# A change to a kernel

A Trainium2 kernel in Tile. Each change is traced through the code before it is run; then its result is given, and at the end why.

## The inputs

From the reference program:

~~~python
kernel_name = 'mk_gps_d1_gnn_r16_e137e6'
~~~

The reference program's inputs, by name, type and shape:

~~~text
x: float32 [625, 512]
src: int32 [10625]
dst: int32 [10625]
edge_attr_512: float32 [10625, 512]
L0_gnn_path_coeffs: float32 [64]
L0_gnn_path_indices: int32 [64, 3]
L0_mix_W_qkv: float32 [512, 1536]
L0_mix_random_matrix: float32 [64, 32]
L0_mix_W_out: float32 [512, 512]
L0_mix_b_out: float32 [512]
L0_ffn_Wr: float32 [512, 64]
L0_ffn_sWg: float32 [2, 512, 512]
L0_ffn_sWu: float32 [2, 512, 512]
L0_ffn_sWd: float32 [2, 512, 512]
L0_ffn_Wg: float32 [64, 512, 512]
L0_ffn_Wu: float32 [64, 512, 512]
L0_ffn_Wd: float32 [64, 512, 512]
~~~

## The kernel

This version passes the check below. Parts that the changes do not touch are left out, as marked.

~~~python
from contextlib import ExitStack
import concourse.bass as bass
import concourse.tile as tile
from concourse import mybir
from concourse.masks import make_identity
from concourse._compat import with_exitstack
F32 = mybir.dt.float32
F32R = mybir.dt.float32r
BF16 = mybir.dt.bfloat16
I32 = mybir.dt.int32
AF = mybir.ActivationFunctionType
ALU = mybir.AluOpType
AX = mybir.AxisListType
PSUM = bass.MemoryType.PSUM
DRAM = bass.MemoryType.DRAM
DVE, SPE = mybir.EngineType.DVE, mybir.EngineType.SP
N, D, E = 625, 512, 10625
TN, NT = 125, 5
TE, NTE = 125, 85
NPATH, NSEG, U = 64, 16, 32
WT = 2
NW = (NTE + 1) // WT
T = 8
GROUPS = [(0, 5)] + [(t, T) for t in range(5, NTE, T)]
NG = len(GROUPS)
AHEAD_P = 2
# ... lines 27 to 33 stand in the diff
CLASSES = ((15, 125), (27, 96), (54, 64), (64, 32))
EPS = 1e-5
def slots_of(place):
    return next(c for p, c in CLASSES if place < p)
def windows(g):
    return [(0,), (1, 2), (3, 4)] if g == 0 else [(j, j + 1) for j in range(0, T, WT)]
def window_of(g):
    return (GROUPS[g][0] + 1) // WT
def node_tiles(g):
    t0, nt = GROUPS[g]
    lo = int(N * TE * t0 / E) - 20
    hi = int(N * TE * (t0 + nt) / E) + 20
    return [q for q in range(NT) if lo < (q + 1) * TN and hi >= q * TN]
@with_exitstack
def tile_gps(ctx: ExitStack, tc: tile.TileContext, x, src, dst, ea, pc, pi, wqkv, rmat, wout, bout,
             wr, swg, swu, swd, wg, wu, wd, out, dbg=None):
    nc = tc.nc
    const = ctx.enter_context(tc.tile_pool(name="const", bufs=1))
# ... lines 52 to 57 stand in the diff
    psR = pre.enter_context(tc.tile_pool(name="psR", bufs=2, space=PSUM))
    psT = pre.enter_context(tc.tile_pool(name="psT", bufs=4, space=PSUM))
    psA = pre.enter_context(tc.tile_pool(name="psA", bufs=2, space=PSUM))
    attc = ExitStack()
# ... lines 62 to 67 stand in the diff
    xn_d = dram.tile([N, D], F32, name="xn_d")
    hx_d = dram.tile([N, D + NX], F32, name="hx_d")
    eps = const.tile([128, 1], F32, name="eps")
    nc.vector.memset(eps, EPS)
    warm = const.tile([128, 1], F32, name="warm")
    nc.scalar.activation(warm, eps, AF.Sqrt)
    ei = gnn.tile([NTE, 2, TE], I32, tag="st_t", name="ei", bufs=2)
    for k, s in enumerate((src, dst)):
        nc.scalar.dma_start(ei[:, k, :], s.rearrange("(t p) -> t p", p=TE))
    xb = xpool.tile([TN, NT, D], F32, name="xb")
# ... lines 78 to 80 left out
    pint = xpool.tile([1, 3 * NPATH], I32, name="pint")
    ident = const.tile([128, 128], F32, name="ident")
    make_identity(nc, ident)
    iot = const.tile([128, 128], F32, name="iot")
    nc.gpsimd.iota(iot, pattern=[[1, 128]], base=0, channel_multiplier=0, allow_small_or_imprecise_dtypes=True)
    row_i = const.tile([128, 1], I32, name="row_i")
# ... lines 87 to 93 stand in the diff
        nc.gpsimd.memset(lohi[:, 1, t0:t0 + nt], float((qs[-1] + 1) * TN))
    ef = gnn.tile([NTE, 2, TE], F32, tag="ot_t", name="ef", bufs=1)
    nc.vector.tensor_copy(ef, ei)
    t = tp([TE, 2, NTE])
    for k in range(2):
        nc.tensor.transpose(t[:, k, :], ef[:, k, :], ident[:NTE, :NTE])
    srcT = xpool.tile([TE, NTE], I32, name="srcT")
    nc.vector.tensor_copy(srcT, t[:, 0, :])
    dstT = xpool.tile([TE, NTE], F32, name="dstT")
    nc.vector.tensor_copy(dstT, t[:, 1, :])
    tb = tp([128, NW])
    nc.tensor.matmul(tb[:, 0:1], ones[0:1, :], dstT[0:1, 0:1], start=True, stop=True)
    nc.tensor.matmul(tb[:, 1:NW], ones[0:1, :], dstT[0:1, 1:NTE:WT], start=True, stop=True)
    ea_t, x1_t = {}, {}
    def load_ea(g):
        t0, nt = GROUPS[g]
        a = ring.tile([128, T, D], F32, tag="ring", name="ea_t")
        ea_t[g] = a
        nc.sync.dma_start(a[:TE, 0:nt, :], ea[t0 * TE:(t0 + nt) * TE, :].rearrange("(t p) d -> p t d", p=TE))
    def load_x1(g, rows=None):
        t0, nt = GROUPS[g]
        b = ring.tile([128, T, D], F32, tag="ring", name="x1_t")
        x1_t[g] = b
        for i in range(nt):
            nc.gpsimd.indirect_dma_start(out=b[:TE, i, :], out_offset=None, in_=xn_d if rows is None else rows,
# ... lines 119 to 122 left out
    base = xpool.tile([128, NW], F32, name="base")
    nc.vector.tensor_copy(base, tb)
    relf = xpool.tile([TE, NTE], F32, name="rel")
    nc.vector.tensor_tensor(relf[:, 0:1], dstT[:, 0:1], base[:TE, 0:1], op=ALU.subtract)
    nc.vector.tensor_tensor(relf[:, 1:].rearrange("p (w r) -> p w r", r=WT),
                            dstT[:, 1:].rearrange("p (w r) -> p w r", r=WT),
                            base[:TE, 1:].unsqueeze(2).to_broadcast([TE, NW - 1, WT]), op=ALU.subtract)
    bad, bad2 = lohi[:, 2, :], lohi[:, 3, :]
    nc.vector.tensor_tensor(bad, dstT, lohi[:, 0, :], op=ALU.is_lt)
    nc.vector.tensor_tensor(bad2, dstT, lohi[:, 1, :], op=ALU.is_ge)
    nc.vector.tensor_tensor(bad, bad, bad2, op=ALU.add)
    nc.vector.scalar_tensor_tensor(bad, relf, 0.0, bad, op0=ALU.is_lt, op1=ALU.add)
    nc.vector.scalar_tensor_tensor(bad, relf, float(U), bad, op0=ALU.is_ge, op1=ALU.add)
    nbad = xpool.tile([TE, 1], F32, name="nbad")
    nc.vector.tensor_reduce(nbad, bad, axis=AX.X, op=ALU.add)
    t = tp([128, 1])
    nc.tensor.matmul(t, ones[:TE, :], nbad, start=True, stop=True)
    slow = const.tile([128, 1], F32, name="slow")
    nc.vector.tensor_single_scalar(slow, t, 0.0, op=ALU.is_gt)
    slow_i = xpool.tile([1, 1], I32, name="slow_i")
    nc.vector.tensor_copy(slow_i, slow[0:1, :])
    mv = const.tile([TN, NT, 2], F32, name="mv")
    rs = const.tile([TN, NT], F32, name="rs")
    def stats(q):
        st = work.tile([TN, 6], F32, name="st")
# ... lines 148 to 150 left out
    def normed(dst_ap, q):
        nc.vector.reciprocal(rs[:, q:q + 1], rs[:, q:q + 1])
        nc.vector.tensor_scalar(dst_ap, xb[:, q, :], mv[:, q, 0:1], rs[:, q:q + 1], op0=ALU.subtract, op1=ALU.mult)
    xn_all = ring.tile([128, T, D], F32, tag="ring", name="xn_all")
# ... lines 155 to 162 left out
    off = xpool.tile([1, 3 * NPATH], I32, name="off")
    nc.vector.tensor_single_scalar(off, pint, 5, op=ALU.logical_shift_left)
    n0 = GROUPS[0][1]
    mv0 = const.tile([TE, n0, 2], F32, name="mv0")
    rs0 = const.tile([TE, n0, 2], F32, name="rs0")
    def norm_rows(i):
        nc.vector.reciprocal(rs0[:, i, 0:1], rs0[:, i, 0:1])
        nc.vector.scalar_tensor_tensor(rs0[:, i, 1:2], mv0[:, i, 0:1], -1.0, rs0[:, i, 0:1], op0=ALU.mult,
                                       op1=ALU.mult)
        nc.scalar.activation(x1_t[0][:TE, i, :], x1_t[0][:TE, i, :], AF.Identity, bias=rs0[:, i, 1:2],
                             scale=rs0[:, i, 0:1])
    for i in range(n0):
        st = work.tile([TN, 6], F32, name="st")
        nc.vector.bn_stats(st, x1_t[0][:TE, i, :])
        nc.vector.bn_aggr(mv0[:, i, :], st)
        nc.scalar.activation(rs0[:, i, 0:1], mv0[:, i, 1:2], AF.Sqrt, bias=eps[:TE, :])
# ... lines 179 to 181 left out
    def path_regs(b):
        _, regs = nc.values_load_multi_w_load_instructions(
            off[0:1, 3 * PB * b:3 * PB * (b + 1)], engines=[DVE], min_val=0, max_val=480,
            skip_runtime_bounds_check_because="path indices name one of 16 segments")
        return regs
    pcol = xpool.tile([128, 3], I32, name="pcol")
# ... lines 188 to 194 stand in the diff
        for h in range(2):
            nc.sync.dma_start(pcol[h * 64:(h + 1) * 64, :], pi)
            nc.sync.dma_start(ccol[h * 64:(h + 1) * 64, :], pc.rearrange("(p o) -> p o", o=1))
            nc.sync.dma_start(rr[h * 64:(h + 1) * 64, h * 32:(h + 1) * 32], rmat)
        nc.sync.dma_start(bo, bout.rearrange("(o d) -> o d", o=1).to_broadcast([TN, D]))
        nc.sync.dma_start(wr_s, wr.rearrange("(k p) e -> p k e", p=128))
    row = const.tile([128, 1], F32, name="row")
# ... lines 202 to 213 stand in the diff
        nc.vector.tensor_single_scalar(r32_i[:, 0:1], row_i, 31, op=ALU.bitwise_and)
        nc.vector.tensor_single_scalar(r32_i[:, 1:2], row_i, 5, op=ALU.arith_shift_right)
        nc.vector.tensor_copy(r32, r32_i)
        nc.vector.tensor_scalar(blk4, iot[:, 0:4], r32[:, 1:2], None, op0=ALU.is_equal)
    def constants_2():
        for g in range(NG):
            nw = len(windows(g))
            tmp = work.tile([128, 4], F32, name="tmp4")
            nc.vector.tensor_tensor(tmp[:, :nw], base[:, window_of(g):window_of(g) + nw], blk4[:, :nw], op=ALU.mult)
            nc.vector.tensor_reduce(nodeid[:, g:g + 1], tmp[:, :nw], axis=AX.X, op=ALU.add)
        nc.vector.tensor_scalar(nodeid, nodeid, r32[:, 0:1], None, op0=ALU.add)
        pf = const.tile([128, 3], F32, name="pf")
        nc.vector.tensor_copy(pf, pcol)
        nc.vector.memset(wps, 0.0)
        for h in range(2):
            s = slice(h * 64, (h + 1) * 64)
            nc.vector.tensor_scalar(wps[s, :, h], iot[s, 0:NSEG], pf[s, 2:3], ccol[s, :], op0=ALU.is_equal,
                                    op1=ALU.mult)
        nc.vector.tensor_scalar(tri, iot[:TN, 0:TN], row[:TN, :], None, op0=ALU.is_gt)
# ... lines 233 to 240 stand in the diff
    gover = keep.tile([TN, NT, NX], F32, name="gover")
    idx = keep.tile([128, NX], I32, name="idx")
    eid = keep.tile([1, NX], I32, name="eid")
# ... lines 244 to 250 stand in the diff
            skip_runtime_bounds_check_because="a permutation of the experts")
        for i in ins:
            tc.keep_in_program_order(i)
        return vs[0]
    def of_expert(s, r, v):
        if v is None:
            return s[r].rearrange("(k p) f -> p k f", p=128)
        return s.rearrange("e (k p) f -> p e k f", p=128)[:, bass.ds(v, 1)].rearrange("p o k f -> p (o k) f")
    pairs, thirds, ids = {}, {}, {}
    def load_pair(r):
        ids[r] = expert_id(r, SPE) if r >= NSTAT else None
        w = ring.tile([128, 2, 4, D], F32, tag="ring", name="wgu")
        for i, s in enumerate((wg, wu)):
# ... lines 264 to 272 stand in the diff
    def load_shared(e):
        wsh[e] = []
        for i, s in enumerate((swg, swu, swd)):
            w = wpools["S"].tile([128, 4, D], F32, tag=f"ws{i}", name=f"ws{i}")
            nc.sync.dma_start(w, s[e].rearrange("(k p) f -> p k f", p=128))
            wsh[e].append(w)
    def by_pair(ap):
        return ap.rearrange("r (s j v) -> r j s v", s=NSEG, v=2)
    def path_sum(src_t, rows, res):
# ... lines 282 to 285 left out
        for j4 in range(4):
            t = tp([128, 4, 128])
            for j in range(4):
                c = (4 * j4 + j) * 128
                nc.tensor.transpose(t[:, j, :rows], src_t[:rows, c:c + 128], ident[:rows, :rows])
            if j4:
                if sums is None:
                    sums = tp([128, 4, 128])
                sum_up(j4 - 1)
            st = gnn.tile([128, 4, 128], F32, name="st_t", bufs=2)
            nc.scalar.copy(st[:, :, :rows], t[:, :, :rows])
            yield 700
        sum_up(3)
        ot = gnn.tile([128, 4, 128], F32, name="ot_t", bufs=1)
        nc.scalar.copy(ot[:, :, :rows], sums[:, :, :rows])
        yield 300
        t = tp([128, 4, 128])
        for j4 in range(4):
            nc.tensor.transpose(t[:rows, j4, :], ot[:, j4, :rows], ident)
        res.append(t[:rows].rearrange("r a (b s v) -> r (a b) s v", s=NSEG, v=2))
        yield 430
# ... lines 307 to 318 stand in the diff
            nc.sync.dma_start(xe[:TE, 1, :], ea[bass.ds(tt * TE, TE), :])
            nc.vector.tensor_copy(ix, srcT[:, bass.ds(tt, 1)])
# ... lines 321 to 327 stand in the diff
                    nc.vector.tensor_tensor(pt[:TE, b * PB + p, :], xe[:TE, 0, bass.ds(regs[3 * p], U)],
                                            xe[:TE, 1, bass.ds(regs[3 * p + 1], U)], op=ALU.mult)
            for q in range(NT):
                s = gnn.tile([128, TN], F32, tag="sel", name="slow_s")
                nc.vector.tensor_scalar(s[:TE], iot[:TE, 0:TN], float(q * TN), dc, op0=ALU.add, op1=ALU.is_equal)
                for c in range(4):
                    t = tp([TN, D])
                    nc.tensor.matmul(t, s[:TE], pt[:TE, 16 * c:16 * c + 16, :].rearrange("p a u -> p (a u)"),
                                     start=True, stop=True)
                    a = acc[q].rearrange("r (u p) -> r u p", p=NPATH)[:, :, 16 * c:16 * c + 16]
                    nc.vector.tensor_tensor(a, t.rearrange("r (p u) -> r u p", u=U), a, op=ALU.add)
        for q in range(NT):
            res = []
            for _ in path_sum(acc[q], TN, res):
                pass
            nc.vector.tensor_tensor(by_pair(xb[:, q, :]), res[0], by_pair(xb[:, q, :]), op=ALU.add)
    watt = {}
    CH = ((0, 500), (500, 125))
    def load_watt(part, engine):
        w = att.tile([128, 4, D], F32, tag="watt", bufs=2, name=f"watt{part}")
# ... lines 348 to 352 left out
    def feature_map(part, dst_t):
        w = watt[part]
        for mm in range(2):
            ys = []
            for m in (2 * mm, 2 * mm + 1):
                y = att.tile([128, N], F32, tag="yT", bufs=2, name="yT")
                ys.append(y)
                for a, n in CH:
                    t = tp([128, 512])
# ... lines 362 to 366 left out
                    nc.scalar.copy(y[:, a:a + n], t[:, :n])
                    yield 860
            for a, n in CH:
                t = tp([128, 512])
                for j in range(2):
                    nc.tensor.matmul(t[j * 64:(j + 1) * 64, :n], rr, ys[j][:, a:a + n], start=True, stop=True)
                ex = att.tile([128, 512], F32, tag="ex", name="ex", bufs=2)
# ... lines 374 to 376 left out
                nc.vector.scalar_tensor_tensor(dst_t[:, mm, a:a + n], t[:, :n], 0.0, ex[:, :n], op0=ALU.max,
                                               op1=ALU.add)
    def attention():
        fT = att.tile([128, 2, N], F32, tag="fT", bufs=1, name="kfT")
        yield from feature_map(1, fT)
        load_watt(0, nc.sync)
        kf = att.tile([TN, NT, 256], F32, name="kf")
        kvs = []
        for mm in range(2):
            va = att.tile([TN, NT, 257], F32, name="va")
            nc.gpsimd.memset(va[:, :, 256:257], 1.0)
            for q in range(NT):
                t = tp([TN, 256])
# ... lines 390 to 394 left out
                nc.scalar.copy(va[:, q, 0:256], t)
                yield 860
            for qs in ((0, 1, 2, 3), (4,)):
                t = tp([TN, 4, 128])
                for i, q in enumerate(qs):
                    nc.tensor.transpose(t[:, i, :], fT[:, mm, q * TN:(q + 1) * TN], ident)
                nc.scalar.copy(kf[:, qs[0]:qs[0] + len(qs), mm * 128:(mm + 1) * 128], t[:, :len(qs), :])
                yield 300
            t = tp([128, 257])
# ... lines 404 to 407 left out
            kv = att.tile([128, 260], F32, name=f"kv{mm}")
            kvs.append(kv)
            nc.vector.tensor_tensor(kv[:, 0:256].rearrange("p (h f) -> p h f", h=4),
                                    t[:, 0:256].rearrange("p (h f) -> p h f", h=4),
                                    blk4.unsqueeze(2).to_broadcast([128, 4, 64]), op=ALU.mult)
            nc.vector.tensor_scalar(kv[:, 256:260], blk4, t[:, 256:257], None, op0=ALU.mult)
        load_watt(3, nc.sync)
        fT = att.tile([128, 2, N], F32, tag="fT", bufs=1, name="qfT")
        yield from feature_map(0, fT)
        zs, zTs = {}, {}
        def weighted(q):
            z = att.tile([TN, D], F32, tag="yT", name="z", bufs=2)
            zs[q] = z
            for mm in range(2):
                t = tp([TN, 260])
                nc.tensor.matmul(t, fT[:, mm, q * TN:(q + 1) * TN], kvs[mm], start=True, stop=True)
                yield 440
                rz = work.tile([TN, 4], F32, name="rz")
                nc.vector.tensor_scalar(rz, t[:, 256:260], 1e-6, None, op0=ALU.add)
# ... lines 427 to 430 left out
        def turned(q):
            t = tp([128, 4, TN])
            z = zs.pop(q)
            for k in range(4):
                nc.tensor.transpose(t[:, k, :], z[:, k * 128:(k + 1) * 128], ident[:TN, :TN])
            zTs[q] = att.tile([128, 4, TN], F32, tag="ex", name="zT", bufs=2)
            nc.scalar.copy(zTs[q], t)
            yield 430
        def projected(q):
            t = tp([TN, D])
            zT = zTs.pop(q)
# ... lines 442 to 444 left out
            nc.vector.tensor_tensor(xb[:, q, :], t, xb[:, q, :], op=ALU.add)
            mixed.add(q)
        yield from weighted(0)
        for q in range(NT):
            if q + 1 < NT:
                yield from weighted(q + 1)
            yield from turned(q)
            if q:
# ... lines 453 to 459 stand in the diff
        nc.sync.dma_start(out[q * TN:(q + 1) * TN, :], xb[:, q, :])
        yield 0
        normed(hx[:, 0:D], q)
        nc.scalar.activation(warm, eps, AF.Exp)
        yield 0
        yield 0
        t = tp([128, 4, TN])
        for k in range(4):
            nc.tensor.transpose(t[:, k, :], hx[:, k * 128:(k + 1) * 128], ident[:TN, :TN])
        hT = work.tile([128, 4, TN], F32, tag="hT", name="hT")
        nc.scalar.copy(hT, t)
        yield 430
        t = tp([TN, NX])
        for k in range(4):
            nc.tensor.matmul(t, hT[:, k, :], wr_s[:, k, :], start=(k == 0), stop=(k == 3))
        yield 430
        m8 = work.tile([TN, 8], F32, name="m8")
        nc.vector.max(m8, t)
        ng = work.tile([TN, 2], F32, name="ng")
        nc.vector.tensor_scalar(ng[:, 0:1], m8[:, 0:1], -1.0, None, op0=ALU.mult)
        nc.vector.memset(m8[:, K:8], 3e38)
        mr = work.tile([TN, NX], F32, name="mr")
        nc.vector.match_replace(mr, m8, t, -3e38)
        nc.vector.tensor_single_scalar(masks[:, q, :], mr, -3e38, op=ALU.is_equal)
        pr = work.tile([TN, NX], F32, name="pr")
        nc.scalar.activation(pr, t, AF.Exp, bias=ng[:, 0:1])
        nc.scalar.activation(warm, eps, AF.Sqrt)
        done.add(("chosen", q))
        yield 430
        nc.vector.tensor_tensor(pr, pr, masks[:, q, :], op=ALU.mult)
        nc.vector.tensor_reduce(ng[:, 1:2], pr, axis=AX.X, op=ALU.add)
        nc.vector.reciprocal(ng[:, 1:2], ng[:, 1:2])
        gt = hx[:, D:D + NX]
        nc.vector.tensor_scalar(gt, pr, ng[:, 1:2], None, op0=ALU.mult)
# ... lines 494 to 545 stand in the diff
        nc.vector.scalar_tensor_tensor(key[:, NX:NX + 1], t[:, NX:NX + 1], float(NX), row[:NX, :], op0=ALU.mult,
                                       op1=ALU.subtract)
        cmp_ = work.tile([NX, NX], F32, name="cmp_", bufs=1)
        nc.vector.tensor_scalar(cmp_[:, NSTAT:], key[:, NSTAT:NX], key[:, NX:NX + 1], None, op0=ALU.is_gt)
        nc.vector.tensor_reduce(rank, cmp_[:, NSTAT:], axis=AX.X, op=ALU.add)
        nc.vector.tensor_scalar(rank, rank, float(NSTAT), mov, op0=ALU.add, op1=ALU.mult)
        nc.vector.tensor_tensor(rank, rank, stay, op=ALU.add)
        perm = work.tile([NX, NX], F32, name="perm", bufs=1)
        perms.append(perm)
        nc.vector.tensor_scalar(perm, iot[:NX, 0:NX], rank, None, op0=ALU.is_equal)
        yield 300
        t = tp([1, NX])
        nc.tensor.matmul(t, row[:NX, :], perm, start=True, stop=True)
# ... lines 559 to 572 stand in the diff
        nc.tensor.matmul(t, idx_t, perms[0], start=True, stop=True)
        nc.vector.tensor_copy(idx, t)
        yield 1500
    acc, added, mixed, done = {}, set(), set(), set()
    last_g = {q: max(g for g in range(NG) if q in node_tiles(g)) for q in range(NT)}
    first_g = {q: min(g for g in range(NG) if q in node_tiles(g)) for q in range(NT)}
    def group_tail(g, rsb, rows):
        qs = node_tiles(g)
        sel = {}
        for q in qs:
            s = gnn.tile([128, TN], F32, name="sel")
            sel[q] = s
            nc.vector.tensor_scalar(s[:rows, :], iot[:rows, 0:TN], float(q * TN), nodeid[:rows, g:g + 1], op0=ALU.add,
                                    op1=ALU.is_equal)
        res = []
        yield from path_sum(rsb, rows, res)
        r2 = gnn.tile([128, D], F32, name="r2_t", bufs=1)
        nc.scalar.copy(by_pair(r2[:rows, :]), res[0])
        yield 0
        for q in qs:
            if g == first_g[q]:
                acc[q] = psA.tile([TN, D], F32, tag="acc", name=f"acc{q}")
            nc.tensor.matmul(acc[q], sel[q][:rows, :], r2[:rows, :], start=(g == first_g[q]), stop=(g == last_g[q]))
            yield 860
        for q in qs:
# ... lines 598 to 651 stand in the diff
                return next(gens[0])
            except StopIteration:
                gens.pop(0)
                feed()
        return None
    def step_routers():
        feed()
        cost = 0
        for gen in list(routers):
            try:
                cost += next(gen)
# ... lines 663 to 665 left out
    def pump(credit):
        feed()
        for gens in (tails, tails):
            c = step(gens)
            if c is not None:
                credit -= c
        credit -= step_routers()
        while credit > 0:
            c = step(slowly)
            if c is None:
                break
            credit -= max(c, 200)
        feed()
        return min(credit, 0)
    def prefetch():
        if "att" not in done:
            return
        if "A" not in wpools:
            attc.close()
# ... lines 685 to 690 stand in the diff
    for q in range(NT):
        t = tp([128, 4, TN])
        for k in range(4):
            nc.tensor.transpose(t[:, k, :], xns[q][:, k * 128:(k + 1) * 128], ident[:TN, :TN])
        nc.scalar.copy(xnT[:, :, q * TN:(q + 1) * TN], t)
# ... lines 696 to 701 left out
    nc.vector.tensor_scalar(slow, slow, -4096.0, None, op0=ALU.mult)
    nc.vector.tensor_scalar(relf, relf, slow[:TE], None, op0=ALU.add)
# ... lines 704 to 707 left out
    slowly.append(attention())
    dhs, rsbs, pts, ras = {}, {}, {}, {}
    def products(g, b):
        t0, nt = GROUPS[g]
        if b == 0:
            dh = gnn.tile([128, T, 32], F32, name="dh")
            dhs[g] = dh
# ... lines 715 to 721 stand in the diff
                                    ea_t[g][:TE, :nt, bass.ds(regs[3 * p + 1], U)], op=ALU.mult)
        if b == NB_ - 1:
            if g + 2 < NG:
                load_ea(g + 2)
                load_x1(g + 2)
# ... lines 727 to 733 stand in the diff
        c0 = (b % 2) * PB * U
        for r in range(WT):
            for j, w in enumerate(windows(g)):
                if r < len(w):
                    nc.tensor.matmul(ra[32 * j:32 * j + 32, c0:c0 + PB * U], dhs[g][:TE, w[r], :],
                                     pt[:TE, w[r], :, :].rearrange("p a u -> p (a u)"), start=(r == 0),
                                     stop=(r == len(w) - 1))
        if b % 2 == 1:
            nc.scalar.copy(rsbs[g].rearrange("r (u p) -> r u p", p=NPATH)[:rows, :, (b // 2) * 16:(b // 2 + 1) * 16],
                           ra[:rows, :].rearrange("r (p u) -> r u p", u=U))
    NB_ = NPATH // PB
    stream = [(g, b) for g in range(NG) for b in range(NB_)]
    debt = 0
    for gb in stream[:AHEAD_P]:
        products(*gb)
    for i, (g, b) in enumerate(stream):
        if i + AHEAD_P < len(stream):
            products(*stream[i + AHEAD_P])
# ... lines 752 to 754 left out
        if i == 5:
            constants_2()
            for q in range(NT):
                nc.gpsimd.tensor_tensor(xb[:, q, :], xb[:, q, :], bo, op=ALU.add)
        if b == NB_ - 1:
# ... lines 760 to 820 stand in the diff
            return 11.2, 1.4
        return {125: 9.0, 96: 8.5, 64: 5.5, 32: 3.0}[slots_of(it[1])], 9.7
    light = [queues[-1].pop() for _ in range(RES)][::-1]
    items = [("r", r) for r in range(NSTAT)]
    todo_pe, todo_dma = (sum(price(it)[k] for qu in queues for it in qu) for k in (0, 1))
    slope, gap = todo_pe / todo_dma, LEAD
    while any(queues):
        best = min((abs(gap + price(qu[0])[0] - slope * price(qu[0])[1]), j) for j, qu in enumerate(queues) if qu)
        it = queues[best[1]].pop(0)
        gap += price(it)[0] - slope * price(it)[1]
        items.append(it)
# ... lines 832 to 834 left out
    def overflow_gates():
        cp = moe.tile([NX, TN], F32, name="cp", bufs=1)
        nc.vector.memset(cp, float(CLASSES[-1][1]))
        c1 = moe.tile([NX, 1], F32, name="c1", bufs=1)
        for (p, c), (_, below) in zip(CLASSES[:-1], CLASSES[1:]):
            nc.vector.tensor_scalar(c1, rank, float(p), float(c - below), op0=ALU.is_lt, op1=ALU.mult)
            nc.vector.tensor_scalar(cp, cp, c1, None, op0=ALU.add)
        t = psX.tile([128, D], F32, tag="o", name="cap_t")
        nc.tensor.matmul(t[:TN, :NX], cp, ident[:NX, :NX], start=True, stop=True)
        for q in range(NT):
            nc.vector.tensor_copy(gover[:, q, :], slots[:, q, :])
            nc.vector.tensor_tensor(gover[:, q, :], t[:TN, :NX], gover[:, q, :], op=ALU.is_le)
        nc.vector.tensor_tensor(gover, gover, gates, op=ALU.mult)
# ... lines 848 to 858 left out
    def gather(it):
        n = cap(it)
        xg = moe.tile([128, D + NX], F32, name="xg", bufs=6)
        gathered[it] = xg
        if it[0] == "s":
            nc.gpsimd.dma_start(xg[:n, 0:D], hx_d[it[2] * TN:(it[2] + 1) * TN, 0:D])
        else:
            r = it[1]
            nc.gpsimd.indirect_dma_start(out=xg[:n], out_offset=None, in_=hx_d,
                                         in_offset=bass.IndirectOffsetOnAxis(ap=idx[:n, r:r + 1], axis=0))
    def fetch(it):
        if it[0] == "s":
            if it[1] not in wsh:
                load_shared(it[1])
        else:
            if it[1] not in pairs:
                load_pair(it[1])
            if it[1] not in thirds:
                load_third(it[1])
# ... lines 878 to 889 stand in the diff
                wparts[it, i] = in_parts(weights(it)[i])
    def products(t, x, w):
        n = t.shape[0]
        terms = [(x[0], w[0]), (x[1], w[0]), (x[0], w[1])]
# ... lines 894 to 896 left out
    def transposed(src_t, n, name, parts=False):
        t = psX.tile([128, 4, 128], F32, name="tx")
        for k in range(4):
            nc.tensor.transpose(t[:, k, :n], src_t[:n, k * 128:(k + 1) * 128], ident[:n, :n])
        if parts:
            return to_parts(t, name, n)
        yT = moe.tile([128, 4, 128], F32, name=name)
        nc.scalar.copy(yT[:, :, :n], t[:, :, :n])
        return yT
    def to_parts(t, name, n):
        hi = moe.tile([128, 4, 128], F32R, tag=name, name=name + "h")
        lo = moe.tile([128, 4, 128], F32R, tag="tlo", name=name + "l", bufs=3)
        nc.scalar.activation(hi[:, :, :n], t[:, :, :n], AF.Copy)
        nc.vector.tensor_tensor(lo[:, :, :n], t[:, :, :n], hi.bitcast(F32)[:, :, :n], op=ALU.subtract)
        return hi, lo
# ... lines 912 to 918 left out
    def up(it, xT):
# ... lines 920 to 923 left out
        for s0, n in blocks(cap(it)):
# ... lines 925 to 928 left out
            if n > 64:
                u = psG.tile([128, D], F32, tag="g", name="u")
                for i, t in ((0, g), (1, u)):
                    if full(it):
                        products(t[:n], xT, wparts.pop((it, i)))
                        continue
                    for k in range(4):
                        nc.tensor.matmul(t[:n], xT[:, k, :n], w[i][:, k, :], start=(k == 0), stop=(k == 3))
                rows, half, cols = slice(0, n), slice(0, n), slice(0, D)
            elif n == 64:
                for k in range(4):
                    for i in range(2):
                        nc.tensor.matmul(g[i * 64:i * 64 + 64], xT[:, k, s0:s0 + n], w[i][:, k, :], start=(k == 0),
                                         stop=(k == 3))
                u, rows, half, cols = g, slice(64, 128), slice(0, 64), slice(0, D)
            else:
                for k in range(4):
                    for i in range(4):
                        nc.tensor.matmul(g[i * 32:i * 32 + 32, 0:256], xT[:, k, s0:s0 + n],
# ... lines 948 to 950 left out
            nc.scalar.activation(s[rows, cols], g[half, cols], AF.Silu)
# ... lines 952 to 961 left out
    def up_transposed(it, ys):
# ... lines 963 to 967 left out
        yT = moe.tile([128, 4, 128], F32, name="yT")
# ... lines 969 to 1050 left out
    with tc.If(any_v > 0):
        with tc.For_i(0, NX, 1) as e:
            e_v = nc.values_load(ovf_i[0:1, bass.ds(e, 1)], min_val=0, max_val=1)
            with tc.If(e_v > 0):
                w = []
                for i, s in enumerate((wg, wu, wd)):
                    w.append(wpools["S"].tile([128, 4, D], F32, tag=f"ws{i}", name=f"wo{i}"))
                    nc.sync.dma_start(w[i], s.rearrange("e (k p) f -> p e k f", p=128)[:, bass.ds(e, 1)]
                                      .rearrange("p o k f -> p (o k) f"))
                for q in range(NT):
                    xg = moe.tile([128, D + NX], F32, name="xg", bufs=6)
                    nc.sync.dma_start(xg[:TN], hx_d[q * TN:(q + 1) * TN, :])
                    xT = transposed(xg, TN, "xT")
# ... lines 1064 to 1074 left out
                    yT = transposed(y, TN, "yT")
# ... lines 1076 to 1085 left out
def kernel(**inputs):
# ... lines 1087 to 1091 left out
    for name in _INS:
        a = _np.ascontiguousarray(inputs[name])
        arrays[f"in_{name}_dram"] = a
        args.append(nc.dram_tensor(f"in_{name}_dram", a.shape, mybir.dt.from_np(a.dtype), kind="ExternalInput").ap())
    for i, (shape, dtype) in enumerate(_OUTS):
        dt = mybir.dt.from_np(_np.dtype(dtype))
        args.append(nc.dram_tensor(f"out_{i}_dram", shape, dt, kind="ExternalOutput").ap())
# ... lines 1099 to 1102 left out
~~~

## The check

Each version is built for the chip and then run in the instruction-level simulator with its race detector on. The run must end, and the outputs must be finite and agree with the reference within bounds. A version can fail by a data race, a semaphore race, a deadlock, NaN or inf, wrong values, a read of memory that it has not written, or a refusal by the build. The simulator fills memory that was never written with NaN and refuses most reads of bytes that still belong to an earlier tile. Tile gives a tile its slot at its first write; tiles of one tag take their slots in the order in which the code first writes them, while other ready work may be reordered; a deadlock over slots is found when the kernel is built.

## Change 1, to the kernel above

~~~diff
--- before.py
+++ after.py
@@ -27,7 +27,6 @@
 CRED = 1700
 LEAD = 10.0
 RES = 5
-SHQ = 0
 PB = 8
 NX, K = 64, 6
 NSTAT = 4
@@ -52,6 +51,7 @@
     keep = ctx.enter_context(tc.tile_pool(name="keep", bufs=1))
     dram = ctx.enter_context(tc.tile_pool(name="dram", bufs=1, space=DRAM))
     ring = ctx.enter_context(tc.tile_pool(name="ring", bufs=4))
+    p8 = ctx.enter_context(tc.tile_pool(name="p8", bufs=1))
     pre = ExitStack()
     gnn = pre.enter_context(tc.tile_pool(name="gnn", bufs=2))
     work = pre.enter_context(tc.tile_pool(name="work", bufs=2))
@@ -62,6 +62,8 @@
     wrc = ctx.enter_context(ExitStack())
     ordered = ExitStack()
     ordered.enter_context(tc.manual_schedule(engines={mybir.EngineType.PE, DVE, mybir.EngineType.Activation}))
+    def block(tag, shape, dtype=F32, name="blk"):
+        return p8.tile(shape, dtype, tag=tag, name=name)
     def tp(shape, name="tp"):
         return psT.tile(shape, F32, tag="tp", name=name)
     xpool = pre.enter_context(tc.tile_pool(name="xpool", bufs=1))
@@ -87,7 +89,7 @@
     nc.gpsimd.iota(row_i, pattern=[[0, 1]], base=0, channel_multiplier=1)
     ones = const.tile([128, 128], F32, name="ones")
     nc.vector.memset(ones, 1.0)
-    lohi = gnn.tile([TE, 4, NTE], F32, tag="rsb", name="lohi")
+    lohi = work.tile([TE, 4, NTE], F32, tag="hT", name="lohi")
     for g, (t0, nt) in enumerate(GROUPS):
         qs = node_tiles(g)
         nc.gpsimd.memset(lohi[:, 0, t0:t0 + nt], float(qs[0] * TN))
@@ -188,7 +190,7 @@
     ccol = xpool.tile([128, 1], F32, name="ccol")
     rr = xpool.tile([128, 64], F32, name="rr")
     nc.gpsimd.memset(rr, 0.0)
-    bo = xpool.tile([TN, D], F32, name="bo")
+    bo = gnn.tile([TN, D], F32, tag="r2_t", name="bo", bufs=1)
     wr_s = xpool.tile([128, 4, NX], F32, name="wr_s")
     wps = xpool.tile([128, NSEG, 2], F32, name="wps")
     def small_loads():
@@ -202,12 +204,17 @@
     r32 = const.tile([128, 2], F32, name="r32")
     blk4 = const.tile([128, 4], F32, name="blk4")
     nodeid = xpool.tile([128, NG], F32, name="nodeid")
-    tri = const.tile([TN, TN], BF16, name="tri")
-    shift = const.tile([TN, TN], BF16, name="shift")
-    stay = const.tile([NX, 1], F32, name="stay")
-    mov = const.tile([NX, 1], F32, name="mov")
-    onesb = const.tile([TN, TN], BF16, name="onesb")
-    twosb = const.tile([TN, TN], BF16, name="twosb")
+    tri = xpool.tile([TN, TN], BF16, name="tri")
+    shift = xpool.tile([TN, TN], BF16, name="shift")
+    stay = xpool.tile([NX, 1], F32, name="stay")
+    mov = xpool.tile([NX, 1], F32, name="mov")
+    onesb = xpool.tile([TN, TN], BF16, name="onesb")
+    after = xpool.tile([TN, TN], BF16, name="after")
+    sides = xpool.tile([TN, TN], BF16, name="sides")
+    rowb = xpool.tile([1, TN], BF16, name="rowb")
+    plusminus = xpool.tile([1, 2 * NX], BF16, name="plusminus")
+    zrow = xpool.tile([1, 512], BF16, name="zrow")
+    onetn = xpool.tile([32, 2, 32], BF16, name="onetn")
     def constants_1():
         nc.vector.tensor_copy(row, row_i)
         r32_i = const.tile([128, 2], I32, name="r32_i")
@@ -233,8 +240,15 @@
         nc.vector.tensor_scalar(shift, ident[:TN, :TN], -1024.0, None, op0=ALU.mult)
         nc.vector.tensor_single_scalar(mov, row[:NX, :], float(NSTAT), op=ALU.is_ge)
         nc.vector.scalar_tensor_tensor(stay, row[:NX, :], float(NSTAT), row[:NX, :], op0=ALU.is_lt, op1=ALU.mult)
-        nc.vector.memset(onesb, 1.0)
-        nc.vector.memset(twosb, 2.0)
+        nc.vector.tensor_scalar(after, iot[:TN, 0:TN], row[:TN, :], None, op0=ALU.is_le)
+        nc.vector.tensor_tensor(sides, tri, after, op=ALU.subtract)
+        nc.vector.tensor_copy(rowb, iot[0:1, 0:TN])
+        nc.vector.tensor_copy(onetn[:, 0, :], ident[:32, :32])
+        nc.vector.tensor_scalar(onetn[:, 1, :], ident[:32, :32], float(TN), None, op0=ALU.mult)
+        nc.gpsimd.memset(onesb, 1.0)
+        nc.gpsimd.memset(zrow, 0.0)
+        nc.gpsimd.memset(plusminus[:, 0:NX], 1.0)
+        nc.gpsimd.memset(plusminus[:, NX:], -1.0)
     masks = keep.tile([TN, NT, NX], BF16, name="masks")
     gates = keep.tile([TN, NT, NX], F32, name="gates")
     slots = keep.tile([TN, NT, NX], I32, name="slots")
@@ -244,7 +258,7 @@
     rank = keep.tile([NX, 1], F32, name="rank")
     ovf_i = keep.tile([1, NX + 1], I32, name="ovf_i")
     wpools, raw_n = {}, [0]
-    NA, NB = 2, 2
+    NA = 3
     def expert_id(r, engine):
         ins, vs = nc.values_load_multi_w_load_instructions(
             eid[0:1, r:r + 1], engines=[engine], min_val=0, max_val=NX - 1, bass_reorder=False,
@@ -264,9 +278,9 @@
             nc.sync.dma_start(w[:, i], of_expert(s, r, ids[r]))
         pairs[r] = w
     def load_third(r):
-        i = raw_n[0] % (NA + NB)
+        i = raw_n[0] % (NA + 1)
         raw_n[0] += 1
-        w = wpools["A" if i < NA else "B"].tile([128, 4, D], F32, tag="wr", name="wr")
+        w = wpools["A"].tile([128, 4, D], F32, tag="wr", name="wr") if i < NA else block("pt0", [128, 4, D], name="wr")
         nc.sync.dma_start(w, of_expert(wd, r, ids[r]))
         thirds[r] = w
     wsh = {}
@@ -307,12 +321,11 @@
     def slow_path():
         big = ring.tile([128, T, D], F32, tag="ring", name="slow_a").rearrange("p (h a) d -> p h (a d)", h=2)
         acc = [big[:TN, 0], big[:TN, 1]]
-        acc += [gnn.tile([128, NPATH * U], F32, tag="rsb", name="slow_b")[:TN] for _ in range(2)]
-        acc.append(gnn.tile([128, NPATH * U], F32, tag="pt", name="slow_c", bufs=AHEAD_P + 1)[:TN])
+        acc += [block(b, [128, NPATH * U], name="slow_b")[:TN] for b in ("rsb0", "rsb1", "pt2")]
         for a in acc:
             nc.vector.memset(a, 0.0)
         with tc.For_i(0, NTE, 1) as tt:
-            xe = gnn.tile([128, T, PB, U], F32, tag="pt", name="slow_x", bufs=AHEAD_P + 1)
+            xe = block("pt0", [128, T, PB, U], name="slow_x")
             xe = xe.rearrange("p t a u -> p t (a u)").rearrange("p (k t) u -> p k (t u)", k=4)
             ix = work.tile([TE, 1], I32, name="slow_ix", bufs=1)
             dc = work.tile([TE, 1], F32, name="slow_dc", bufs=1)
@@ -321,7 +334,7 @@
             nc.vector.tensor_copy(dc, dstT[:, bass.ds(tt, 1)])
             nc.gpsimd.indirect_dma_start(out=xe[:TE, 0, :], out_offset=None, in_=xn_d,
                                          in_offset=bass.IndirectOffsetOnAxis(ap=ix[:, 0:1], axis=0))
-            pt = gnn.tile([128, NPATH, U], F32, tag="pt", name="slow_p", bufs=AHEAD_P + 1)
+            pt = block("pt1", [128, NPATH, U], name="slow_p")
             for b in range(NPATH // PB):
                 regs = path_regs(b)
                 for p in range(PB):
@@ -453,7 +466,7 @@
                 yield from projected(q - 1)
         yield from projected(NT - 1)
         done.add("att")
-    tab = []
+    tab, last_t, load_t, upto = [], [], [], []
     def choose(q):
         hx = work.tile([TN, D + NX], F32, tag="hx", name="hx", bufs=2)
         stats(q)
@@ -494,52 +507,52 @@
         nc.sync.dma_start(hx_d[q * TN:(q + 1) * TN, :], hx)
         nc.gpsimd.tensor_copy(gates[:, q, :], gt)
         done.add(("router", q))
+    def prepare_places():
+        nc.tensor.matmul(tab[0].rearrange("p v e s -> p (v e s)"), zrow[:, 0:32], zrow, start=True, stop=False)
+        nc.tensor.matmul(last_t[0], rowb, plusminus, start=True, stop=False)
+        nc.tensor.matmul(load_t[0], zrow[:, 0:NX], zrow[:, 0:NX + 1], start=True, stop=False)
+    def count(r):
+        if r < NT - 1:
+            nc.tensor.matmul(last_t[0][:, 0:NX], onesb, masks[:, r, :], start=False, stop=False)
+        else:
+            nc.tensor.matmul(last_t[0][:, 0:NX], after, masks[:, r, :], start=False, stop=False)
+            nc.tensor.matmul(last_t[0][:, NX:], sides, masks[:, r, :], start=False, stop=True)
+        nc.tensor.matmul(load_t[0][:, 0:NX], onesb[:, 0:NX], masks[:, r, :], start=False, stop=False)
+        nc.tensor.matmul(load_t[0][:, NX:], masks[:, r, :], onesb[:, 0:1], start=False, stop=(r == NT - 1))
     def place(q):
-        t = tp([TN, 2, NX])
         last = q == NT - 1
-        for r in range(q):
-            nc.tensor.matmul(t[:, 0, :], onesb, masks[:, r, :], start=(r == 0), stop=False)
+        pos = slots[:, q, :]
+        count(q)
         if not last:
-            nc.tensor.matmul(t[:, 0, :], shift, masks[:, q, :], start=(q == 0), stop=False)
-        nc.tensor.matmul(t[:, 0, :], tri, masks[:, q, :], start=False, stop=True)
-        if last:
-            for r in range(NT):
-                nc.tensor.matmul(t[:, 1, :], onesb if r == q else twosb, masks[:, r, :], start=(r == 0),
-                                 stop=(r == NT - 1))
-        pos = slots[:, q, :]
-        if not last:
-            nc.vector.tensor_scalar(pos, t[:, 0, :], 1024.0, None, op0=ALU.add)
+            t = tp([TN, NX])
+            for r in range(q):
+                nc.tensor.matmul(t, onesb, masks[:, r, :], start=(r == 0), stop=False)
+            nc.tensor.matmul(t, shift, masks[:, q, :], start=(q == 0), stop=False)
+            nc.tensor.matmul(t, tri, masks[:, q, :], start=False, stop=True)
+            yield 200
+            nc.vector.tensor_scalar(pos, t, 1024.0, None, op0=ALU.add)
         else:
-            rk = work.tile([TN, NX], F32, name="rk", bufs=1)
-            nc.vector.tensor_copy(rk, t[:, 0, :])
             alt = work.tile([TN, NX], F32, name="alt", bufs=1)
-            nc.vector.tensor_scalar(alt, t[:, 1, :], row[:TN, :], None, op0=ALU.add)
-            nc.vector.scalar_tensor_tensor(alt, rk, -2.0, alt, op0=ALU.mult, op1=ALU.add)
-            nc.vector.scalar_tensor_tensor(alt, masks[:, q, :], 0.0, alt, op0=ALU.is_equal, op1=ALU.mult)
-            nc.vector.tensor_tensor(pos, alt, rk, op=ALU.add)
+            nc.vector.tensor_tensor(alt, last_t[0][:, NX:], masks[:, q, :], op=ALU.mult)
+            nc.vector.tensor_tensor(pos, last_t[0][:, 0:NX], alt, op=ALU.add)
         ab = work.tile([TN, 2, NX], I32, name="ab", bufs=1)
+        nc.vector.tensor_single_scalar(ab[:, 0, :], pos, 31, op=ALU.bitwise_and)
         nc.vector.tensor_single_scalar(ab[:, 1, :], pos, 5, op=ALU.arith_shift_right)
-        nc.vector.tensor_single_scalar(ab[:, 0, :], pos, 31, op=ALU.bitwise_and)
-        bq = work.tile([TN, NX, 4], BF16, name="bq")
-        nc.vector.tensor_tensor(bq, iot[:TN, None, 0:4].to_broadcast([TN, NX, 4]),
-                                ab[:, 1, :].unsqueeze(2).to_broadcast([TN, NX, 4]), op=ALU.is_equal)
-        oa = gnn.tile([128, NX, 64], BF16, tag="pt", name="oa", bufs=AHEAD_P + 1)[:TN, :, 0:32]
-        nc.vector.tensor_tensor(oa, iot[:TN, None, 0:32].to_broadcast([TN, NX, 32]),
-                                ab[:, 0, :].unsqueeze(2).to_broadcast([TN, NX, 32]), op=ALU.is_equal)
-        vq = work.tile([TN, NX, 4, 2], BF16, name="vq", bufs=3)
-        nc.gpsimd.tensor_scalar(vq[:, :, :, 0], bq, row[:TN, :], None, op0=ALU.mult)
-        nc.gpsimd.tensor_scalar(vq[:, :, :, 1], bq, float(q), None, op0=ALU.mult)
+        abb = work.tile([TN, 2, NX], BF16, name="abb", bufs=1)
+        nc.vector.tensor_copy(abb, ab)
+        oa = block(("rsb1", "pt2")[q % 2], [128, 2, 32, NX], BF16, name="oa")[:TN, 0]
+        vq = work.tile([TN, 2, 4, NX], BF16, name="vq", bufs=3)
+        nc.vector.tensor_tensor(oa, upto[0][:TN], abb[:, 0:1, :].to_broadcast([TN, 32, NX]), op=ALU.is_equal)
+        nc.vector.tensor_tensor(vq[:, 1], upto[0][:TN, 0:4], abb[:, 1:2, :].to_broadcast([TN, 4, NX]), op=ALU.is_equal)
+        nc.vector.tensor_scalar(vq[:, 0], vq[:, 1], row[:TN, :], None, op0=ALU.mult)
+        nc.vector.tensor_scalar(vq[:, 1], vq[:, 1], float(q), None, op0=ALU.mult)
         yield 400
         for e in range(NX):
-            nc.tensor.matmul(tab[0][:, e, :, :], oa[:, e, :], vq[:, e, :, :], start=False,
-                             stop=(q == NT - 1 and e == NX - 1))
+            nc.tensor.matmul(tab[0][:, :, e, :], oa[:, :, e], vq[:, :, :, e], start=False,
+                             stop=(last and e == NX - 1))
         yield 1700
     def ordering():
-        t = tp([NX, NX + 1])
-        for r in range(NT):
-            nc.tensor.matmul(t[:, 0:NX], onesb[:, 0:NX], masks[:, r, :], start=(r == 0), stop=(r == NT - 1))
-        for r in range(NT):
-            nc.tensor.matmul(t[:, NX:NX + 1], masks[:, r, :], onesb[:, 0:1], start=(r == 0), stop=(r == NT - 1))
+        t = load_t[0]
         key = work.tile([NX, NX + 1], F32, name="key", bufs=1)
         nc.vector.scalar_tensor_tensor(key[:, 0:NX], t[:, 0:NX], float(NX), iot[:NX, 0:NX], op0=ALU.mult,
                                        op1=ALU.subtract)
@@ -559,14 +572,13 @@
         nc.vector.tensor_copy(eid, t)
         yield 200
     def tabulate():
-        tabs = work.tile([32, NX, 4, 2], F32, tag="hT", name="tabs")
+        tabs = work.tile([32, 2, NX, 4], BF16, tag="vq", name="tabs", bufs=3)
         nc.scalar.copy(tabs, tab[0])
-        idx_e = work.tile([128, NX], F32, name="idx_e", bufs=1)
+        t = tp([NX, 128])
         for sb in range(4):
-            nc.vector.scalar_tensor_tensor(idx_e[32 * sb:32 * sb + 32, :], tabs[:, :, sb, 1], float(TN),
-                                           tabs[:, :, sb, 0], op0=ALU.mult, op1=ALU.add)
-        t = tp([NX, 128])
-        nc.tensor.transpose(t, idx_e, ident)
+            for v in range(2):
+                nc.tensor.matmul(t[:, 32 * sb:32 * sb + 32], tabs[:, v, :, sb], onetn[:, v, :], start=(v == 0),
+                                 stop=(v == 1))
         idx_t = work.tile([NX, 128], F32, name="idx_t", bufs=1)
         nc.scalar.copy(idx_t, t)
         t = tp([128, NX])
@@ -598,54 +610,14 @@
             if g == last_g[q]:
                 nc.vector.tensor_tensor(xb[:, q, :], acc[q], xb[:, q, :], op=ALU.add)
                 added.add(q)
-    shared_done = set()
-    def shared_early(e, q):
-        sp = gnn.tile([128, 4, D], F32, tag="rsb", name="sh_t")
-        xg, s = sp[:TN, 0, :], sp[:TN, 1, :]
-        xT = sp[:, 2, 0:4 * TN].rearrange("p (k c) -> p k c", k=4)
-        yT = sp[:, 3, 0:4 * TN].rearrange("p (k c) -> p k c", k=4)
-        nc.gpsimd.dma_start(xg, hx_d[q * TN:(q + 1) * TN, 0:D])
-        yield 0
-        yield 0
-        t = tp([128, 4, TN])
-        for k in range(4):
-            nc.tensor.transpose(t[:, k, :], xg[:, k * 128:(k + 1) * 128], ident[:TN, :TN])
-        nc.scalar.copy(xT, t)
-        yield 430
-        for i in range(2):
-            t = tp([TN, D])
-            for k in range(4):
-                nc.tensor.matmul(t, xT[:, k, :], wsh[e][i][:, k, :], start=(k == 0), stop=(k == 3))
-                yield 860
-            if i == 0:
-                nc.scalar.activation(s, t, AF.Silu)
-            else:
-                nc.vector.tensor_tensor(s, t, s, op=ALU.mult)
-        yield 0
-        t = tp([128, 4, TN])
-        for k in range(4):
-            nc.tensor.transpose(t[:, k, :], s[:, k * 128:(k + 1) * 128], ident[:TN, :TN])
-        nc.scalar.copy(yT, t)
-        yield 430
-        t = tp([TN, D])
-        for k in range(4):
-            nc.tensor.matmul(t, yT[:, k, :], wsh[e][2][:, k, :], start=(k == 0), stop=(k == 3))
-            yield 860
-        nc.vector.tensor_tensor(xg, t, xg, op=ALU.add)
-        nc.gpsimd.dma_start(out[q * TN:(q + 1) * TN, :], xg, accum_op=ALU.add)
-        yield 0
-        shared_done.add((e, q))
     tails, routers, slowly = [], [], []
     perms = []
-    routed, shq = [0], [0]
+    routed = [0]
     def feed():
         q = routed[0]
         if q < NT and q in added and q in mixed and len(routers) < (2 if "att" in done else 1):
             routers.append(choose(q))
             routed[0] += 1
-        if not slowly and "post" in done and wsh and shq[0] < SHQ and ("router", shq[0]) in done:
-            slowly.append(shared_early(0, shq[0]))
-            shq[0] += 1
     def step(gens):
         while gens:
             try:
@@ -685,6 +657,10 @@
             for n, b in (("S", 1), ("A", NA)):
                 wpools[n] = wrc.enter_context(tc.tile_pool(name="wp" + n, bufs=b, side="right", reuse_waits="tile"))
             load_shared(0)
+            late = attc.enter_context(tc.tile_pool(name="late", bufs=1, side="right", reuse_waits="tile"))
+            upto.append(late.tile([128, 32, NX], BF16, name="upto"))
+            nc.gpsimd.iota(upto[0], pattern=[[1, 32], [0, NX]], base=0, channel_multiplier=0,
+                           allow_small_or_imprecise_dtypes=True)
     att = attc.enter_context(tc.tile_pool(name="att", bufs=1, side="right", reuse_waits="tile"))
     load_watt(1, nc.sync)
     xnT = att.tile([128, 4, N], F32, name="xnT")
@@ -715,7 +691,7 @@
             nc.vector.tensor_tensor(dh[:TE, :nt, :], iot[:TE, None, 0:32].to_broadcast([TE, nt, 32]),
                                     relf[:, t0:t0 + nt].unsqueeze(2).to_broadcast([TE, nt, 32]), op=ALU.is_equal)
         regs = path_regs(b)
-        pt = gnn.tile([128, T, PB, U], F32, name="pt", bufs=AHEAD_P + 1)
+        pt = block(f"pt{(g * NB_ + b) % (AHEAD_P + 1)}", [128, T, PB, U], name="pt")
         pts[g, b] = pt
         for p in range(PB):
             nc.vector.tensor_tensor(pt[:TE, :nt, p, :], x1_t[g][:TE, :nt, bass.ds(regs[3 * p], U)],
@@ -727,7 +703,7 @@
     def aggregate(g, b):
         rows = 32 * len(windows(g))
         if b == 0:
-            rsbs[g] = gnn.tile([128, NPATH * U], F32, name="rsb")
+            rsbs[g] = block(f"rsb{g % 2}", [128, NPATH * U], name="rsb")
         if b % 2 == 0:
             ras[0] = psR.tile([128, D], F32, name="ra")
         ra, pt = ras[0], pts.pop((g, b))
@@ -760,61 +736,50 @@
             tails.append(group_tail(g, rsbs.pop(g), 32 * len(windows(g))))
         debt = pump(debt + (CRED if GROUPS[g][1] == T else CRED // 2))
         prefetch()
-    zrow = work.tile([1, 512], BF16, tag="vq", name="zrow", bufs=3)
-    nc.vector.memset(zrow, 0.0)
-    tab.append(psR.tile([32, NX, 4, 2], F32, tag="ra", name="tab"))
-    nc.tensor.matmul(tab[0].rearrange("p e s v -> p (e s v)"), zrow[:, 0:32], zrow, start=True, stop=False)
+    while "att" not in done:
+        pump(CRED)
+    prefetch()
+    tab.append(psR.tile([32, 2, NX, 4], F32, tag="ra", name="tab"))
+    last_t.append(psA.tile([TN, 2 * NX], F32, tag="acc", name="last_t"))
+    load_t.append(psR.tile([NX, NX + 1], F32, tag="ra", name="load_t"))
+    prepare_places()
     order = ordering()
     places = [place(q) for q in range(NT)]
     ahead = 0
-    def fill():
-        credit = 500
-        while credit > 0:
-            c = step(slowly)
-            if c is None:
-                break
-            credit -= max(c, 200)
-    while "att" not in done:
-        pump(CRED)
-    prefetch()
-    done.add("post")
+    todo = [0, 1, 2, 3]
     while NT - 1 not in added:
         step(tails)
         step_routers()
         if ahead < 3 and ("chosen", ahead) in done:
+            if ahead - todo[0] == 2:
+                next(places[todo.pop(0)], None)
+            next(places[ahead])
             next(places[ahead])
             ahead += 1
-        fill()
-    todo = [0, 1, 2, 3]
     while ("router", NT - 1) not in done:
         step_routers()
-        if todo and ahead < NT - 1 and ("chosen", ahead) in done and ahead - todo[0] < 3:
+        if todo and ahead < NT - 1 and ("chosen", ahead) in done and ahead - todo[0] < 2:
+            next(places[ahead])
             next(places[ahead])
             ahead += 1
         elif todo and todo[0] < ahead:
             next(places[todo.pop(0)], None)
-        fill()
     while todo:
         next(places[todo.pop(0)], None)
     for g_ in [places[4], order, places[4], order, tabulate()]:
         next(g_, None)
-        fill()
     for g_ in places + [order]:
         next(g_, None)
     if dbg:
         nc.sync.dma_start(dbg["xb"].rearrange("(q p) d -> p q d", p=TN), xb)
         nc.sync.dma_start(dbg["idx"], idx)
-    while slowly:
-        pump(1200)
-        prefetch()
+    attc.close()
     pre.close()
     ordered.close()
     moe = ctx.enter_context(tc.tile_pool(name="moe", bufs=2, reuse_waits="tile"))
-    hpool = ctx.enter_context(tc.tile_pool(name="hpool", bufs=2, reuse_waits="tile"))
-    wpools["B"] = ctx.enter_context(tc.tile_pool(name="wpB", bufs=NB, reuse_waits="tile"))
     psG = ctx.enter_context(tc.tile_pool(name="psG", bufs=4, space=PSUM, reuse_waits="tile"))
     psX = ctx.enter_context(tc.tile_pool(name="psX", bufs=2, space=PSUM, reuse_waits="tile"))
-    sh = [("s", e, q) for e in range(2) for q in range(NT) if (e, q) not in shared_done]
+    sh = [("s", e, q) for e in range(2) for q in range(NT)]
     queues = [sh] + [[("r", r) for r in range(NSTAT, NX) if slots_of(r) == c] for _, c in CLASSES]
     def price(it):
         if it[0] == "s":
@@ -878,12 +843,14 @@
     def weights(it):
         return wsh[it[1]] if it[0] == "s" else (pairs[it[1]][:, 0], pairs[it[1]][:, 1], thirds[it[1]])
     def in_parts(w):
-        hi = hpool.tile([128, 4, D], F32R, name="whi")
+        i = parts_n[0] % 2
+        parts_n[0] += 1
+        hi = block(("pt1", "rsb0")[i], [128, 4, D], F32R, name="whi")
         nc.scalar.activation(hi, w, AF.Copy)
-        lo = hpool.tile([128, 4, D], F32R, name="wlo")
+        lo = block(("pt2", "rsb1")[i], [128, 4, D], F32R, name="wlo")
         nc.vector.tensor_tensor(lo, w, hi.bitcast(F32), op=ALU.subtract)
         return hi, lo
-    wparts = {}
+    wparts, parts_n = {}, [0]
     def split(it, which):
         if it[0] == "r" and slots_of(it[1]) == TN:
             for i in which:
~~~

### Trace

1. The diff in order.
- `SHQ`, `NB`, `shared_early`, `fill`, `hpool` and `wpB` go. `NA` becomes 3.
- Pool `p8` (bufs=1) gains tags pt0..pt2, rsb0, rsb1, taking over gnn's pt and rsb, wlo/whi, `oa`, the fourth `wr`, and the slow path's buffers.
- `lohi` moves to tag hT, `bo` to tag r2_t.
- The tri family moves to xpool. New: `after`, `sides`, `rowb`, `plusminus`, `onetn`.
- `place` accumulates in `last_t` (psA) and `load_t` (psR). `tab` becomes [32,2,NX,4]. `upto` sits in a right-side pool `late`.
- `tabulate` uses matmuls, and the end loops are rewritten.

2. Space. p8 holds five tags. pt is 8·8·32·4 = 8192 B, rsb 64·32·4 = 8192 B, `oa` 2·32·64·2 = 8192 B, and whi and wr 4·512·4 = 8192 B, so 40960 B. The old gnn held three pt and two rsb, the same 40960 B. In the last phase 32 KiB of hpool and 16 KiB of wpB leave and p8 stays, a saving of 8 KiB. On the right, S 24576 + A 24576 + late 4096 = 53248 B opens where att closed. The att tiles that are visible come to about 52.8 KB. bo's 2048 B leaves xpool, while new rows of about 2.2 KB enter it and rk, idx_e and bq leave work. Hidden lines prevent an exact total, but the net growth is a few hundred bytes.

3. Can the pt tags with one slot deadlock? `block(f"pt{(g * NB_ + b) % (AHEAD_P + 1)}"`: at i=0, products(2) takes pt2. At i=1, products(3) takes pt0, and aggregate(0) was emitted at i=0. At i=85, products(87) takes pt0, last read by aggregate(84). Each reader precedes its next writer in program order. `rsb{g % 2}`: group 10 takes rsb0, after tail 8. A tail has 6 yields in path_sum, one for r2, and one per node tile, about 10 steps, and 16 steps run per group. That closes it.

4. `bo` in tag r2_t with bufs=1: would r2 wait for ever? bo is read at `if i == 5`. Group 0's tail is appended at i=7, so r2's first write is emitted after bo's reads. It waits only on the Pool additions to xb. `lohi` in tag hT is 4·85·4 = 1360 B against 2000 B, and its reads end long before choose(0).

5. Does `last_t` block on an accumulator whose last matmul comes later on PE? psA has two slots, and `last_t` follows acc4 in tag acc, so it takes acc3's slot. Group 10 starts at t0=77, lo = 566−20 = 546, so only q=4 qualifies. Group 9 starts at 69, lo = 507−20 = 487 < 500, so it is last for q=3. acc4 begins at group 8 (hi = 507+20 = 527 ≥ 500; group 7 gives 468). Is tail 9 finished when prepare_places is emitted? From its append, two steps per pump give 2+14+2 = 18 steps, and 10 are needed. So acc3's `tensor_tensor` precedes `last_t` in DVE order, and acc4 sits in the other bank. `tab` and `load_t` take psR's two slots after the final `ra` copies. No cycle.

6. Zero regions. Each of the three tiles has its own bank. The one `start=True` in each covers every column used: 512 of tab, 128 of last_t, 65 of load_t. The Trainium skill's PSUM page says that a matmul without first_mm adds where the bit is set, so later start=False matmuls add to the seed. `last_t[0][:, 0:NX]` never carries stop=True itself; the same page says that last_mm has no observable effect on hardware, and the `sides` matmul into the same bank carries stop=True.

7. Arithmetic of the last tile. First half: p + prior + Σ masks at rows k ≥ p (`after`: is_le). Second half: −p + before − after. An unselected entry gets p + prior + after; the old form gave p + 2·prior + total − 2rk + rk, which is the same. A selected entry gets prior + before, the old rk. rowb ≤ 124 and sides ±1 are exact in BF16. Each DVE instruction has one PSUM input.

8. One-hots. abb holds pos & 31 and pos >> 5. With the 1024 offset the shift gives 32..47, exact in BF16 and matching none of upto's 0..3. The table matmul writes [32,2,4] from lhsT [125,32] and rhs [125,2,4], so the shapes agree. In tabulate, lhsT is [32,64] and rhs [32,32]; v=0 gives the row and v=1 gives 125·q, since `onetn[:, 1, :]` is 125·I. The BF16 copy is exact for values ≤ 124. The four starts in one bank are successive closed groups, and first_mm clears bits, not data.

9. Is `upto` written before use? prefetch fills it once att is done, and `while "att" not in done` followed by `prefetch()` precedes every place call. Pool iota writes SBUF with the imprecise flag, and the slot waits on att's tiles. constants_2 runs at i=5, before prepare_places reads rowb, plusminus and zrow. `attc.close()` at the end closes late, the newest right-side pool.

10. Generator counts and the `oa` slots. place yields 200, 400, 1700; the loops call next twice, then once. At ahead=2 with todo[0]=0, place 0's matmuls are emitted before place 2 takes rsb1. The second loop requires a difference below 2, so place 1 is popped before place 3 takes pt2. Could router 4 finish before place 3 starts? choose has about eight steps and at most two run together, so with both chosen in one step, one pop and then place 3 still fit. place 4 yields only 400 and 1700. Its first next runs count(4), completing load_t before `order` reads it, and order's second next precedes tabulate's perms and idx. rsb1 was last read by tail 9, which has ended; rsb0 belongs to tail 10 and no oa takes it.

11. Last phase. wr cycles through A, A, A, pt0; whi and wlo alternate pt1/pt2 and rsb0/rsb1, a depth of two as in hpool. No tag serves two kinds at once there, and the readers of these tags from the earlier phase come first in the code. Other uses of `NB`, `hpool`, `shared_done` or `twosb` could only be in left-out lines.

12. Weighing. The riskiest new access is `last_t` in psA while tail 10 still accumulates. The finished tail 9 closes it, since acc3's slot is free and acc4's bank is another. The space total is tight but nearly unchanged, and no printed line yields a fault. The forecast is a pass, with leftover risk in space.

Verdict before the run: it passes the check (chance of passing: 77 in 100).

### Result

The version passed the check.

## Why change 1 passed

A near version deadlocked:

~~~text
DeadlockException: Deadlock detected!
Tile whi_9317 (needed by I-9318, InstActivation from kernel.py::847) is waiting for a slot of tag 'pt1' of pool 'p8' (bufs=1); all of that tag's slots are held by whi_9291.
Tile ws0_13201 (needed by I-13202, InstDMACopy from kernel.py::291) is waiting for a slot of tag 'ws0' (without tag= or offset=, a tile's tag is its name) of pool 'wpS' (bufs=1); all of that tag's slots are held by ws0_8591.
Tile ws1_13203 (needed by I-13204, InstDMACopy from kernel.py::291) is waiting for a slot of tag 'ws1' (without tag= or offset=, a tile's tag is its name) of pool 'wpS' (bufs=1); all of that tag's slots are held by ws1_8593.
[cut]
~~~

From that version to this one:

~~~diff
--- before.py
+++ after.py
@@ -747,12 +747,14 @@
     places = [place(q) for q in range(NT)]
     ahead = 0
+    todo = [0, 1, 2, 3]
     while NT - 1 not in added:
         step(tails)
         step_routers()
         if ahead < 3 and ("chosen", ahead) in done:
+            if ahead - todo[0] == 2:
+                next(places[todo.pop(0)], None)
             next(places[ahead])
             next(places[ahead])
             ahead += 1
-    todo = [0, 1, 2, 3]
     while ("router", NT - 1) not in done:
         step_routers()
~~~

The place most easily broken is tag `rsb1`, which holds `oa`. `block(("rsb1", "pt2")[q % 2], ...)` gives place 0 and place 2 the same single slot. The matmuls that read place 0's `oa` come only at its third `next`. The rule, from the code (`bufs=1`, the `ordered` manual schedule) and the message's slot wait, is that the old tile's last reader must come before the new tile's first write wherever it would otherwise stand behind work that needs the stalled engine.

In the passing version, `if ahead - todo[0] == 2` pops place 0 and emits those matmuls before place 2's second `next` writes `oa`. The second loop keeps the same distance with `ahead - todo[0] < 2`.

The near version lacks that pop. Its first loop may raise `ahead` to 3 with none of place 0's matmuls into `tab` emitted. Place 2's `oa` write then stalls in-order DVE. Later routers need DVE, and place 0's matmuls into `tab` stand behind their PE work, so the cycle closes.

The printed message names `pt1` and `wpS`, not `rsb1`, and is cut. Likely those are followers: `whi_9291` cannot be released while its DVE subtraction waits. The two versions differ only in this pop and the earlier `todo`, so the fault lies there. No program was built, so nothing reaches a chip.

The trace in hindsight. The forecast was right. Step 10 decided it: it saw that place 0's matmuls come before place 2 takes `rsb1`. Step 12 named `last_t` as the riskiest access instead; the near run points to the `oa` slots.

Step 2 is false: "a saving of 8 KiB". hpool's 32 KiB, wpB's 16 KiB and the old A's 16 KiB make 64 KiB; p8's 40 KiB and the new A's 24 KiB make 64 KiB, so the saving is 0. Its "the net growth is a few hundred bytes" is false too: with `twosb` and two buffers of `bq` gone and `abb` new, the printed tiles outside the right side shrink by about 1.4 KB, against at most about 430 B more on the right. Step 10's "about eight steps" is loose: `choose` has six yields, so seven calls.

Steps 2 and 11 rested partly on left-out lines. The pass settles the space doubt and the left-out uses of removed names for this build.

To carry over. When generators that share one-slot tags are advanced in stages, check that the stage reading the old tile is emitted before the next owner's first write in every driving loop, including the early one.
